# A change to a kernel

A Trainium2 kernel in raw Bass. Each change is traced through the code before it is run; then its result is given, and at the end why.

## The inputs

From the reference program:

~~~python
kernel_name = 'mk_gnn_resnorm_d2_gnn_r8_adb0f5'
~~~

The reference program's inputs, by name, type and shape:

~~~text
x: float32 [6250, 160]
src: int32 [106250]
dst: int32 [106250]
edge_attr_4: float32 [106250, 4]
edge_attr_64: float32 [106250, 64]
node_vec1: float32 [6250, 1]
L0_gnn_w_att: float32 [256, 1]
L0_gnn_b_att: float32 [1]
L0_gnn_d2t_w1: float32 [192, 256]
L0_gnn_d2t_b1: float32 [256]
L0_gnn_d2t_g1: float32 [256]
L0_gnn_d2t_be1: float32 [256]
L0_gnn_d2t_w2: float32 [256, 128]
L0_gnn_d2t_b2: float32 [128]
L0_gnn_d2t_g2: float32 [128]
L0_gnn_d2t_be2: float32 [128]
L0_gnn_t2d_w1: float32 [192, 256]
L0_gnn_t2d_b1: float32 [256]
L0_gnn_t2d_g1: float32 [256]
L0_gnn_t2d_be1: float32 [256]
L0_gnn_t2d_w2: float32 [256, 128]
L0_gnn_t2d_b2: float32 [128]
L0_gnn_t2d_g2: float32 [128]
L0_gnn_t2d_be2: float32 [128]
L0_gnn_node_w: float32 [256, 128]
L0_gnn_node_b: float32 [128]
L0_gnn_node_g: float32 [128]
L0_gnn_node_be: float32 [128]
L0_gnn_self_w: float32 [128, 128]
L0_gnn_self_b: float32 [128]
L0_gnn_self_g: float32 [128]
L0_gnn_self_be: float32 [128]
L1_gnn_wm000: float32 [64, 1, 64]
L1_gnn_wm011: float32 [64, 1, 32]
L1_gnn_wm101: float32 [32, 1, 32]
L1_gnn_wm110: float32 [32, 1, 64]
L1_gnn_lm0: float32 [64, 64]
L1_gnn_lm1: float32 [32, 32]
L1_gnn_wu000: float32 [64, 64, 64]
L1_gnn_wu011: float32 [64, 32, 32]
L1_gnn_wu101: float32 [32, 64, 32]
L1_gnn_wu110: float32 [32, 32, 64]
L1_gnn_lu0: float32 [64, 64]
L1_gnn_lu1: float32 [32, 32]
~~~

## The kernel

This version passes the check below. Parts that the changes do not touch are left out, as marked.

~~~python
from contextlib import ExitStack
from itertools import count
import concourse.bass as bass
from concourse import mybir
F32 = mybir.dt.float32
I32 = mybir.dt.int32
BF16 = mybir.dt.bfloat16
ALU = mybir.AluOpType
ACT = mybir.ActivationFunctionType
AX_X = mybir.AxisListType.X
RMAX = bass.bass_isa.ReduceOp.max
RADD = bass.bass_isa.ReduceOp.add
P = 128
N = 6250
NBLK = -(-N // P)
# ... lines 16 to 18 left out
D = 128
DX = 160
EA = 64
H = 256
BINS = 2 * NBLK
M0, M1 = 64, 32
CHUNK = 512
PER = CHUNK // P
CHUNKS = -(-E // CHUNK)
LAST = E - (CHUNKS - 1) * CHUNK
HALF = CHUNKS // 2
# ... lines 30 to 32 left out
STEP = 4
GROUPS = -(-((E + BINS * (P - 1)) // P + STEP - 1) // STEP) * STEP
STEPS = GROUPS // STEP
LOT = 4
LOTS = -(-STEPS // LOT)
SLOTS = LOTS * LOT * STEP
TABLE = 8 * P
# ... lines 40 to 45 left out
RW = 72
# ... lines 47 to 49 left out
QW = QEND - Q_X
# ... lines 51 to 56 left out
        self.trip, self.at = trip, at
    def back(self, lag):
        return Step(self.trip, self.at - lag)
    def n(self, per=1, plus=0):
        if self.trip is None:
            return self.at * per + plus
        return (self.trip * per if per != 1 else self.trip) + (self.at * per + plus)
    def turn(self, ring, per=1, plus=0):
# ... lines 65 to 68 left out
    def slot(self, ring):
        return self.at % ring
def pipeline(eng, total, unroll, stages):
    most = max(lag for lag, _ in stages)
    lead = -(-(most + unroll) // unroll) * unroll
    trips = (total - lead) // unroll
    def body(step):
        for lag, stage in stages:
            if step.trip is not None or 0 <= step.at - lag < total:
                stage(step.back(lag))
    for at in range(lead):
        body(Step(None, at))
    with eng.Fori(lead, lead + (trips - 1) * unroll + 1, unroll) as trip:
        for u in range(unroll):
            body(Step(trip, u))
    for at in range(lead + trips * unroll, total + most):
        body(Step(None, at))
class Waits:
    def __init__(self, eng, woken):
        self.eng, self.woken = eng, woken
    def wait_ge(self, sem, count):
        if isinstance(count, int):
            if count > 0:
                self.eng.wait_ge(sem, count)
        else:
            self.eng.wait_ge(sem, count)
            self.eng.sem_inc(self.woken, 1)
names = count()
def load_row(eng, row, n, most):
    regs = [eng.alloc_register(f"row_{next(names)}") for _ in range(n)]
    eng.load(regs, row)
    return [eng.snap(reg, donate=True, min_val=0, max_val=most) for reg in regs]
def build(nc, t, out):
    with ExitStack() as ctx:
        ctx.enter_context(nc.allow_non_contiguous_dma(reason="small weights and tables"))
        def sb(name, shape, dt=F32, into=ctx):
            return into.enter_context(nc.sbuf_tensor(name, shape, dt))
        def sem(name):
            return ctx.enter_context(nc.semaphore(name))
        woken = {e: sem(f"woken_{e}") for e in ("sp", "act", "dve", "pe", "pool")}
        dram = {
            "u": nc.dram_tensor("u_table", (2 * NPAD, H), F32).ap(),
            "x1": nc.dram_tensor("x1_table", (2 * NPAD, QROW), F32).ap(),
            "lines": nc.dram_tensor("edge_lines", (2, CHUNKS * CHUNK), BF16).ap(),
            "rec": nc.dram_tensor("records", (P * TABLE, RW), F32).ap(),
            "tab": nc.dram_tensor("group_table", (2, TABLE), I32).ap(),
            "dir": nc.dram_tensor("step_table", (1, TABLE // STEP), I32).ap(),
            "mix": nc.dram_tensor("mix_weights", (QW + DX, DX), F32).ap(),
        }
        x_s = sb("x_s", [P, NBLK, DX])
        ident = sb("ident", [P, P])
# ... lines 120 to 133 stand in the diff
                with nc.sbuf_tensor("pad_rec", [P, 16, RW], F32) as pad_rec:
                    spent = phase_node_tables(kit, first, pad_rec, records_clear, ab_s)
                    with nc.Block() as block:
                        @block.gpsimd
                        def _(pool):
# ... lines 139 to 153 stand in the diff
def lay_first_weights(nc, ctx):
    def sb(name, shape, dt=F32):
        return ctx.enter_context(nc.sbuf_tensor(name, shape, dt))
# ... lines 157 to 161 left out
        "rows": sb("rows", [P, 12, D]),
# ... lines 163 to 169 left out
def phase_node_tables(kit, w, pad_rec, records_clear, ab_s):
    nc, t, out, dram, woken, x_s, ident, iota_f, eps_s, zero_s, tab_s, dir_s, shift = kit
    spent = []
    with ExitStack() as ctx:
        def sb(name, shape, dt=F32):
            return ctx.enter_context(nc.sbuf_tensor("a_" + name, shape, dt))
        def ps(name, shape):
            return ctx.enter_context(nc.psum_tensor("a_" + name, shape, F32))
        def sem(name):
            spent.append(ctx.enter_context(nc.semaphore(name)))
            return spent[-1]
# ... lines 181 to 185 left out
        spread = sb("spread", [3, 2, 4, D])
        p_t = [ps(f"p_t{i}", [P, 512]) for i in range(2)]
        p_u = [ps(f"p_u{i}", [P, 512]) for i in range(2)]
# ... lines 189 to 191 left out
        x_staged, x_turned, xt_ready = sem("a_x_staged"), sem("a_x_turned"), sem("a_xt_ready")
        u_made, u_ready = sem("a_u_made"), sem("a_u_ready")
        u_stored = [sem(f"a_u_stored{i}") for i in range(4)]
        loads = []
# ... lines 196 to 310 left out
        def _(pe):
# ... lines 312 to 314 left out
            def turn(s):
                engine.wait_ge(x_staged, s.n(1, 1))
                if s.trip is not None or s.at >= 2:
                    engine.wait_ge(xt_ready, s.n(1, -1))
                nc.tensor.transpose(p_t[s.slot(2)][:, 0:P], xc[:, s.slot(4), :], ident[:, :]).then_inc(x_turned, 1)
            def product(s):
                h = s.slot(2)
                engine.wait_ge(xt_ready, s.n(1, 1))
# ... lines 323 to 326 left out
                nc.tensor.matmul(p_u[h][:, :], xtb, w["w1x"][:, :, :].rearrange("p d f -> p (d f)"), start=True,
                                 stop=True).then_inc(u_made, 1)
            pipeline(pe, NBLK, 4, [(1, product), (0, turn)])
# ... lines 330 to 342 stand in the diff
        ea4_s = sb("ea4_s", [P, CHUNKS, PER, 4])
# ... lines 344 to 354 left out
        with ExitStack() as c1:
# ... lines 356 to 384 left out
            tab_ready, tab_out, tab_in = sem("b_tab_ready"), sem("b_tab_out"), sem("b_tab_in")
            w_loaded, w_scaled, w_zeroed, w_laid = sem("w_loaded"), sem("w_scaled"), sem("w_zeroed"), sem("w_laid")
            with nc.Block() as block:
                @block.sync
                def _(sp):
                    sp.wait_ge(filled, 3)
                    full = (CHUNKS - 1) * CHUNK
                    for i, name in enumerate(("src", "dst")):
                        whole = t[name][0:HALF * CHUNK].rearrange("(q e) -> q e", q=HALF)
# ... lines 394 to 396 left out
                        sp.dma_start(src_i[i][HALF - 1:HALF, 1, 0:LAST], t[name][full:E].unsqueeze(0)).then_inc(loaded, 16)
# ... lines 398 to 403 left out
                    sp.dma_start(ea4_s[some:some + 1, CHUNKS - 1, 0:LAST - some * PER, :],
                                 ea4[full + some * PER:E, :].unsqueeze(0)).then_inc(ea4_in, 16)
                    sp.wait_ge(line_ready, 1)
                    for i in range(2):
                        sp.dma_start(dram["lines"][i].rearrange("(h q e) -> q h e", h=2, q=HALF), line[:, i, :, :])\
                            .then_inc(line_out, 16)
# ... lines 410 to 416 stand in the diff
                @block.gpsimd
                def _(pool):
                    G = nc.gpsimd
                    G.memset(tri_f[:, :], 1.0).then_inc(made, 1)
# ... lines 421 to 561 left out
        stage = sb("stage", [P, 4, PER, RW])
# ... lines 563 to 572 left out
        multiplied, reduced, limited = sem("s_multiplied"), sem("s_reduced"), sem("s_limited")
# ... lines 574 to 577 left out
        with nc.Block() as block:
# ... lines 579 to 680 left out
            def _(dve):
# ... lines 682 to 698 left out
                def multiply(s):
                    h = s.slot(2)
                    engine.wait_ge(looked, s.n(1, 1))
                    engine.wait_ge(ranked, s.n(1, 1))
                    V.tensor_tensor(sel[:, h, :, :], banks[:, h:h + 2, 0:PER * BINS], masks[:, s.slot(4), :, :], ALU.mult)\
                        .then_inc(multiplied, 1)
                def reduce(s):
                    h = s.slot(2)
                    engine.wait_ge(multiplied, s.n(1, 1))
                    V.reduce_sum(res[:, h, :], sel[:, h, :, :].rearrange("p k (j b) -> p (k j) b", b=BINS), axis=AX_X)\
                        .then_inc(reduced, 1)
# ... lines 710 to 753 left out
                V.tensor_scalar(stats[:, 8:10], stats[:, 2:4], -1.0, None, ALU.mult).then_inc(max_negated, 1)
                dve.wait_ge(log_done, 1)
                link(V.tensor_tensor(stats[:, 2:4], stats[:, 2:4], stats[:, 10:12], ALU.add))
                later = lmax[:, :, :].rearrange("p d e -> p (d e)")[:, 0:SLOTS]
                link(V.tensor_scalar(later, shift[:, :], stats[:, 3:4], None, ALU.mult))
# ... lines 759 to 764 stand in the diff
    c_msg = (M0 + M1) ** -0.5
    small = [("lm0", M0, M0, M0 ** -0.5), ("lm1", M1, M1, M1 ** -0.5), ("wm000", M0, M0, c_msg),
             ("wm101", M1, M1, c_msg), ("wm110", M1, M0, c_msg * 3.0 ** -0.5), ("lu0", M0, M0, M0 ** -0.5)]
    mix = dram["mix"]
    AV = 3 * M1
# ... lines 770 to 772 left out
    for i, (name, k, m, scale) in enumerate(small):
# ... lines 774 to 780 left out
    for i, (name, k, m, scale) in enumerate(small):
# ... lines 782 to 784 left out
    rows = (QW + DX) // 8
    for half in range(2):
# ... lines 787 to 792 left out
    for k in range(3):
        into = slice(k * M1, (k + 1) * M1)
        placed += [(rows_of(X + M0, k)[:, into], raw[0:M1, 1, 0:M1]),
# ... lines 796 to 798 left out
                   (mix[LIN + M0 + k * M1:LIN + M0 + (k + 1) * M1, M0:DX].rearrange("u (w k) -> k u w", k=3)[k],
# ... lines 800 to 802 left out
    act.wait_ge(w_laid, 16 * (2 + len(placed)))
# ... lines 804 to 816 stand in the diff
        turns, floors = sb("turns", [P, 2, LOT, T]), sb("floors", [P, 2, LOT, T])
# ... lines 818 to 840 left out
        h2_ready, summed, added = sem("e_h2_ready"), sem("e_summed"), sem("e_added")
# ... lines 842 to 999 left out
        def _(dve):
# ... lines 1001 to 1070 left out
            def shift2(s):
                d = direction(dve, s)
                engine.wait_ge(scaled2, s.n(1, 1))
                V.tensor_tensor(h2[:, s.slot(2), :, :], h2[:, s.slot(2), :, :],
                                rows[:, bass.ds(d * D + BE2 * D, D)].unsqueeze(1).to_broadcast([P, T, D]), ALU.add)\
                    .then_inc(shifted2, 1)
            def relu2(s):
                engine.wait_ge(shifted2, s.n(1, 1))
# ... lines 1079 to 1085 stand in the diff
                if j or s.trip is not None or s.at >= 1:
                    engine.wait_ge(added, s.n(T, j))
                into = acc[:, bass.ds(place[0][j], 1), :]
                V.tensor_tensor(into, into, p_sum[:, j * D:(j + 1) * D].unsqueeze(1), ALU.add).then_inc(added, 1)
# ... lines 1090 to 1094 left out
                add(s, 3)
# ... lines 1096 to 1102 stand in the diff
            return ctx.enter_context(nc.sbuf_tensor("n_" + name, shape, dt))
        def ps(name):
            return ctx.enter_context(nc.psum_tensor("n_" + name, [P, 512], F32))
        def sem(name):
            return ctx.enter_context(nc.semaphore(name))
        flow = sb("flow", [P, RING, 2, D])
        xb = sb("xb", [P, RING, DX])
# ... lines 1110 to 1129 left out
        block = ctx.enter_context(nc.Block())
        C = 7
# ... lines 1132 to 1137 stand in the diff
                    engine.wait_ge(mv_ready, s.n(1, 1 - RING))
                for i, base in enumerate((NBLK, 0)):
                    nc.gpsimd.tensor_copy(flow[:, r, i, :].unsqueeze(1), acc[:, bass.ds(s.n(1, base), 1), :])
                nc.gpsimd.tensor_copy(xb[:, r, :].unsqueeze(1), x_s[:, bass.ds(s.n(), 1), :]).then_inc(staged, 1)
            def keep(s):
                r = s.slot(RING)
                engine.wait_ge(x1_ready, s.n(1, 1))
                nc.gpsimd.tensor_copy(x_s[:, bass.ds(s.n(), 1), :], x1[:, r, M1:QROW].unsqueeze(1)).then_inc(kept, 1)
            pipeline(pool, NBLK, RING, [(3, keep), (0, stage)])
        @block.tensor
        def _(pe):
            engine = Waits(pe, woken["pe"])
            def turn(s):
# ... lines 1151 to 1253 left out
        def _(sp):
            engine = Waits(sp, woken["sp"])
            def store(s):
                r = s.slot(RING)
                engine.wait_ge(c_ready, s.n(1, 1))
                for d in range(2):
                    sp.dma_start(dram["x1"][bass.ds(s.n(P, d * NPAD), P), :], x1[:, r, :]).then_inc(stored[r], 16)
            pipeline(sp, NBLK, RING, [(0, store)])
# ... lines 1262 to 1268 stand in the diff
            return ctx.enter_context(nc.sbuf_tensor("m_" + name, shape, dt))
        def ps(name):
            return ctx.enter_context(nc.psum_tensor("m_" + name, [P, QW], F32))
        def sem(name):
            return ctx.enter_context(nc.semaphore(name))
        WINDOW, MLOT = HOLD * LOT, LOT
        rec = sb("rec", [P, WINDOW, T, RW])
# ... lines 1276 to 1286 stand in the diff
        def _(sp):
            engine = Waits(sp, woken["sp"])
            def load_lot(s):
                if s.slot(MLOT) == 0:
                    r = s.slot(WINDOW)
                    if s.trip is not None or s.at >= WINDOW:
                        engine.wait_ge(spread_done, s.n(1, MLOT - WINDOW))
                        engine.wait_ge(scaled, s.n(1, MLOT - WINDOW))
# ... lines 1295 to 1300 stand in the diff
            engine = Waits(pool, woken["pool"])
            def gather(s):
                r, g = s.slot(AHEAD), s.slot(WINDOW)
                if s.slot(MLOT) == 0:
                    engine.wait_ge(rec_in[g // MLOT], s.turn(WINDOW, 16, 16 + loads[g // MLOT]))
                if s.trip is not None or s.at >= AHEAD:
                    engine.wait_ge(summed, s.n(1, 1 - AHEAD))
# ... lines 1308 to 1314 left out
        def _(act):
            engine = Waits(act, woken["act"])
            def scale(s):
                r = s.slot(AHEAD)
                engine.wait_ge(x_in[r], s.turn(AHEAD, 16 * T, 16 * T + gathers[r]))
                for j in range(T):
                    last = nc.scalar.mul(q[:, r, j, Q_E0:Q_EC], q[:, r, j, Q_X:Q_E0], rec[:, s.slot(WINDOW), j, R_E0:R_E0 + 1])
                last.then_inc(scaled, 1)
# ... lines 1323 to 1338 left out
        def _(dve):
# ... lines 1340 to 1343 left out
            def spread(s):
                r = s.slot(AHEAD)
                engine.wait_ge(x_in[r], s.turn(AHEAD, 16 * T, 16 * T + gathers[r]))
# ... lines 1347 to 1351 left out
            def compare(s):
                if s.trip is not None or s.at >= RING:
                    engine.wait_ge(summed, s.n(1, 1 - RING))
                V.tensor_tensor(onehot[:, s.slot(RING), :, :], iota_f[:, :].unsqueeze(1).to_broadcast([P, T, P]),
# ... lines 1356 to 1363 stand in the diff
                add(s, 1)
            def add(s, j):
                if j or s.trip is not None or s.at >= 1:
                    engine.wait_ge(added, s.n(T, j))
                into = acc[:, bass.ds(place[0][j], 1), :]
# ... lines 1369 to 1375 stand in the diff
    QC = -(-QW // P)
# ... lines 1377 to 1382 stand in the diff
        def ps(name, cols=512):
            return ctx.enter_context(nc.psum_tensor("f_" + name, [P, cols], F32))
        def sem(name):
# ... lines 1386 to 1392 stand in the diff
        gb = sb("gb", [P, QW])
        x_t, x1_t = sb("x_t", [P, 4, P]), sb("x1_t", [P, 4, P])
        g_t = sb("g_t", [P, QC, P])
# ... lines 1396 to 1416 stand in the diff
        bn_done, mv_ready, dev_ready = sem("f_bn_done"), sem("f_mv_ready"), sem("f_dev_ready")
# ... lines 1418 to 1432 stand in the diff
        first = [(mix_w[0:min(P, QW - c * P), c, :], dram["mix"][c * P:min((c + 1) * P, QW), :]) for c in range(QC)]
        first += [(lin_w[0:M0, 0, :], dram["mix"][QW:QW + M0, :]), (lin_w[0:AV, 1, :], dram["mix"][QW + M0:QW + DX, :])]
        loads += first
        block = ctx.enter_context(nc.Block())
# ... lines 1437 to 1453 left out
        def _(pool):
            engine = Waits(pool, woken["pool"])
            G = nc.gpsimd
# ... lines 1457 to 1467 left out
            def outer_product(s):
# ... lines 1469 to 1479 left out
                term(outer2, 1).then_inc(outer_step, 1)
                engine.wait_ge(outer_step, s.n(3, 1))
                G.tensor_tensor(outer, outer, outer2, ALU.add).then_inc(outer_step, 1)
                engine.wait_ge(outer_step, s.n(3, 2))
# ... lines 1484 to 1491 stand in the diff
            M = nc.tensor.matmul
            pe.wait_ge(arranged, ARRANGED)
            def turn(s):
# ... lines 1495 to 1503 left out
            def aggregate(s):
                engine.wait_ge(gt_ready, s.n(1, 1))
                for c in range(QC):
                    last = M(p_g[:, 0:DX], g_t[:, c, :], mix_w[:, c, :], start=(c == 0), stop=(c == QC - 1))
                last.then_inc(agg_done, 1)
# ... lines 1509 to 1531 stand in the diff
                    engine.wait_ge(ot_ready, s.n(2, q))
                for i in range(4):
                    last = nc.tensor.transpose(p_o[:, i * P:(i + 1) * P], outer[:, (4 * q + i) * P:(4 * q + i + 1) * P],
                                               ident[:, :])
                last.then_inc(o_turned, 1)
            def linear(s):
# ... lines 1538 to 1543 stand in the diff
                M(p_m[:, 0:DX], x1_t[:, s.slot(4), :], lin_w[:, 1, :], start=False, stop=False, skip_group_check=True)
# ... lines 1545 to 1564 stand in the diff
                engine.wait_ge(g_turned, s.n(1, 1))
                A.copy(x_t[:, s.slot(4), :], p_x[:, 0:P])
                A.copy(x1_t[0:AV, s.slot(4), :], p_x[0:AV, P:2 * P]).then_inc(xt_ready, 1)
                A.copy(g_t[:, :, :].rearrange("p c n -> p (c n)"), p_g[:, :]).then_inc(gt_ready, 1)
            def copy_agg(s):
# ... lines 1570 to 1581 stand in the diff
                    engine.wait_ge(linear_done, s.n())
                A.copy(o_t[:, 4 * q:4 * q + 4, :].rearrange("p c n -> p (c n)"), p_o[:, :]).then_inc(ot_ready, 1)
            def deviation(s):
                h = s.slot(2)
                engine.wait_ge(mv_ready, s.n(1, 1))
                A.activation(dev[:, h, :], mv[:, h, 1:2], ACT.Sqrt, bias=eps_s[:, 0:1]).then_inc(dev_ready, 1)
            def finish(s):
                h, r = s.slot(2), s.slot(4)
                engine.wait_ge(off_ready, s.n(1, 1))
# ... lines 1591 to 1598 stand in the diff
            V = nc.vector
# ... lines 1600 to 1607 stand in the diff
            V.scalar_tensor_tensor(out=lin_w[0:M0, 0, 0:M0], in0=ident[0:M0, 0:M0], scalar=2.0,
                                   in1=lin_w[0:M0, 0, 0:M0], op0=ALU.mult, op1=ALU.add).then_inc(arranged, 1)
            vectors = lin_w[0:AV, 1, M0:DX].rearrange("p (u k) -> p k u", k=3)
            V.scalar_tensor_tensor(out=vectors, in0=ident[0:AV, 0:AV].rearrange("p (k u) -> p k u", k=3), scalar=2.0,
# ... lines 1612 to 1651 stand in the diff
                V.bn_stats(bn[:, h, :], p_m[:, 0:DX]).then_inc(bn_done, 1)
                engine.wait_ge(bn_done, s.n(1, 1))
                V.bn_aggr(mv[:, h, :], bn[:, h, :]).then_inc(mv_ready, 1)
            def invert(s):
                h = s.slot(2)
                engine.wait_ge(dev_ready, s.n(1, 1))
                V.reciprocal(inv[:, h, :], dev[:, h, :]).then_inc(inv_done, 1)
# ... lines 1659 to 1668 stand in the diff
    from concourse import mybir as _mybir
# ... lines 1670 to 1682 left out
~~~

## The check

Each version is built for the chip and then run in the instruction-level simulator with its race detector on. The run must end, and the outputs must be finite and agree with the reference within bounds. A version can fail by a data race, a semaphore race, a deadlock, NaN or inf, wrong values, a read of memory that it has not written, or a refusal by the build. The simulator fills memory that was never written with NaN and refuses most reads of bytes that still belong to an earlier tile.

## Change 1, to the kernel above

~~~diff
--- before.py
+++ after.py
@@ -120,14 +120,15 @@
         iota_f = sb("iota_f", [P, P])
         eps_s = sb("eps_s", [P, 1])
         zero_s = sb("zero_s", [P, 1])
-        tab_s = sb("tab_s", [1, 2, TABLE], I32)
-        dir_s = sb("dir_s", [1, TABLE // STEP], I32)
-        shift = sb("shift", [P, SLOTS])
-        kit = (nc, t, out, dram, woken, x_s, ident, iota_f, eps_s, zero_s, tab_s, dir_s, shift)
+        whole = (nc, t, out, dram, woken, x_s, ident, iota_f, eps_s, zero_s)
         rec_in = [sem(f"rec_in{i}") for i in range(AHEAD)]
         rows_in = [sem(f"rows_in{i}") for i in range(AHEAD)]
         records_clear = sem("records_clear")
         with ExitStack() as c:
+            dir_s = sb("dir_s", [1, TABLE // STEP], I32, c)
+            shift = sb("shift", [P, SLOTS], F32, c)
+            tab_s = sb("tab_s", [1, TABLE], I32, c)
+            kit = whole + (tab_s, dir_s, shift)
             first = lay_first_weights(nc, c)
             with ExitStack() as c1:
                 ab_s = c1.enter_context(nc.sbuf_tensor("ab_s", [P, NBLK, 2], F32))
@@ -139,15 +140,15 @@
                             pool.wait_ge(records_clear, 16)
                             for spent_sem in spent:
                                 pool.sem_clear(spent_sem)
-                phase_sort(kit, first, ab_s)
+                spent = phase_sort(kit, first, ab_s)
             with ExitStack() as c2:
                 acc = c2.enter_context(nc.sbuf_tensor("flow_sum", [P, BINS, D], F32))
-                phase_first_edges(kit, first, acc, rec_in, rows_in)
-                phase_first_nodes(kit, first, acc)
+                spent += phase_first_edges(kit, first, acc, rec_in, rows_in)
+                phase_first_nodes(kit, first, acc, spent)
         with ExitStack() as c:
             acc = c.enter_context(nc.sbuf_tensor("mix_sum", [P, NBLK, QW], F32))
-            phase_second_edges(kit, acc, rec_in, rows_in)
-            phase_second_nodes(kit, acc)
+            phase_second_edges(whole, acc, rec_in, rows_in)
+            phase_second_nodes(whole, acc)
 ROWS = ["d2t_b2", "t2d_b2", "d2t_g2", "t2d_g2", "d2t_be2", "t2d_be2", "node_b", "self_b", "node_g", "self_g",
         "node_be", "self_be"]
 B2, G2, BE2, NSB, NSG, NSBE = 0, 2, 4, 6, 8, 10
@@ -330,13 +331,15 @@
     return spent
 def phase_sort(kit, w, ab_s):
     nc, t, out, dram, woken, x_s, ident, iota_f, eps_s, zero_s, tab_s, dir_s, shift = kit
+    spent = []
     with ExitStack() as ctx:
         def sb(name, shape, dt=F32, into=ctx):
             return into.enter_context(nc.sbuf_tensor("b_" + name, shape, dt))
         def ps(name, cols):
             return ctx.enter_context(nc.psum_tensor("b_" + name, [P, cols], F32))
         def sem(name):
-            return ctx.enter_context(nc.semaphore(name))
+            spent.append(ctx.enter_context(nc.semaphore(name)))
+            return spent[-1]
         vals = sb("vals", [P, CHUNKS, 2, PER, 2], BF16)
         locs = sb("locs", [P, TILES, 2])
         col_out = sb("col_out", [P, TILES], I32)
@@ -410,7 +413,7 @@
                     sp.wait_ge(tab_ready, 1)
                     sp.dma_start(dram["tab"].rearrange("c (s p) -> p c s", p=P), tab_i[:, :, :]).then_inc(tab_out, 16)
                     sp.wait_ge(tab_out, 16)
-                    sp.dma_start(tab_s[:, :, :], dram["tab"].unsqueeze(0)).then_inc(tab_in, 16)
+                    sp.dma_start(tab_s[:, :], dram["tab"][0:1, :]).then_inc(tab_in, 16)
                     sp.wait_ge(tab_in, 16)
                     sp.wait_ge(line_out, 32)
                     sp.wait_ge(ea4_in, 48)
@@ -759,6 +762,7 @@
                 link(V.tensor_scalar(shift[:, :], shift[:, :], -1.0, 1.0, ALU.mult, ALU.add))
                 link(V.scalar_tensor_tensor(out=shift[:, :], in0=shift[:, :], scalar=stats[:, 2:3], in1=later,
                                             op0=ALU.mult, op1=ALU.add))
+    return spent
 def lay_mix_weights(kit, act, raw, raw2, eye, w_loaded, w_scaled, w_zeroed, w_laid, zeros):
     nc, t, out, dram, woken, x_s, ident, iota_f, eps_s, zero_s, tab_s, dir_s, shift = kit
     L = "L1_gnn_"
@@ -804,13 +808,15 @@
 def phase_first_edges(kit, w, acc, rec_in, u_in):
     nc, t, out, dram, woken, x_s, ident, iota_f, eps_s, zero_s, tab_s, dir_s, shift = kit
     T = STEP
+    spent = []
     with ExitStack() as ctx:
         def sb(name, shape, dt=F32):
             return ctx.enter_context(nc.sbuf_tensor("e_" + name, shape, dt))
         def ps(name, cols=512):
             return ctx.enter_context(nc.psum_tensor("e_" + name, [P, cols], F32))
         def sem(name):
-            return ctx.enter_context(nc.semaphore(name))
+            spent.append(ctx.enter_context(nc.semaphore(name)))
+            return spent[-1]
         WINDOW = HOLD * LOT
         rec = sb("rec", [P, WINDOW, T, RW])
         index = rec[:, :, :, :].bitcast(I32)
@@ -1079,7 +1085,7 @@
                 V.tensor_scalar(h2[:, s.slot(2), :, :], h2[:, s.slot(2), :, :], 0.0, None, ALU.max).then_inc(h2_ready, 1)
             place = {}
             def add0(s):
-                place[0] = load_row(dve, tab_s[0:1, 0, bass.ds(s.n(T), T)], T, BINS - 1)
+                place[0] = load_row(dve, tab_s[0:1, bass.ds(s.n(T), T)], T, BINS - 1)
                 engine.wait_ge(summed, s.n(1, 1))
                 add(s, 0)
             def add(s, j):
@@ -1096,7 +1102,8 @@
             pipeline(dve, STEPS, WINDOW, [(10, invert2), (3, turn_lot), (10, norm2), (6, variance1), (5, floor_lot),
                                           (11, add0), (10, shift2), (11, add1), (5, join), (11, add2), (7, invert1),
                                           (7, compare), (11, add3), (10, relu2), (7, norm1)])
-def phase_first_nodes(kit, w, acc):
+    return spent
+def phase_first_nodes(kit, w, acc, spent):
     nc, t, out, dram, woken, x_s, ident, iota_f, eps_s, zero_s, tab_s, dir_s, shift = kit
     with ExitStack() as ctx:
         def sb(name, shape, dt=F32):
@@ -1132,6 +1139,8 @@
         @block.gpsimd
         def _(pool):
             engine = Waits(pool, woken["pool"])
+            for spent_sem in spent:
+                pool.sem_clear(spent_sem)
             def stage(s):
                 r = s.slot(RING)
                 if s.trip is not None or s.at >= RING:
@@ -1262,7 +1271,7 @@
             for r in range(RING):
                 engine.wait_ge(stored[r], 32 * len(range(r, NBLK, RING)))
 def phase_second_edges(kit, acc, rec_in, x_in):
-    nc, t, out, dram, woken, x_s, ident, iota_f, eps_s, zero_s, tab_s, dir_s, shift = kit
+    nc, t, out, dram, woken, x_s, ident, iota_f, eps_s, zero_s = kit
     T = 2
     with ExitStack() as ctx:
         def sb(name, shape, dt=F32):
@@ -1276,11 +1285,12 @@
         index = rec[:, :, :, :].bitcast(I32)
         q = sb("q", [P, AHEAD, T, QEND])
         onehot = sb("onehot", [P, RING, T, P])
+        tab_s = sb("tab", [1, TABLE], I32)
         p_q = [ps(f"p_q{i}") for i in range(RING * T)]
         loads = [16 * len(range(r, LOTS, HOLD)) for r in range(HOLD)]
         gathers = [16 * STEP * len(range(r, STEPS, RING)) if r < RING else 0 for r in range(AHEAD)]
         cleared, spread_done, scaled = sem("m_cleared"), sem("m_spread"), sem("m_scaled")
-        summed, added = sem("m_summed"), sem("m_added")
+        summed, added, tab_in = sem("m_summed"), sem("m_added"), sem("m_tab_in")
         block = ctx.enter_context(nc.Block())
         PAIRS = GROUPS // T
         @block.sync
@@ -1295,6 +1305,7 @@
                     sp.dma_start(rec[:, r:r + MLOT, :, :].rearrange("p s t w -> p (s t) w"),
                                  dram["rec"].rearrange("(p g) w -> p g w", p=P)[:, bass.ds(s.n(T), MLOT * T), :])\
                         .then_inc(rec_in[r // MLOT], 16)
+            sp.dma_start(tab_s[:, :], dram["tab"][1:2, :]).then_inc(tab_in, 16)
             pipeline(sp, PAIRS, WINDOW, [(0, load_lot)])
         @block.gpsimd
         def _(pool):
@@ -1356,8 +1367,9 @@
                                 rec[:, s.slot(WINDOW), :, R_LOC1:R_LOC1 + 1].to_broadcast([P, T, P]),
                                 ALU.is_equal).then_inc(spread_done, 1)
             place = {}
+            dve.wait_ge(tab_in, 16)
             def add0(s):
-                place[0] = load_row(dve, tab_s[0:1, 1, bass.ds(s.n(T), T)], T, NBLK - 1)
+                place[0] = load_row(dve, tab_s[0:1, bass.ds(s.n(T), T)], T, NBLK - 1)
                 engine.wait_ge(summed, s.n(1, 1))
                 add(s, 0)
             def add1(s):
@@ -1369,7 +1381,7 @@
                 V.tensor_tensor(into, into, p_q[s.slot(RING) * T + j][:, :].unsqueeze(1), ALU.add).then_inc(added, 1)
             pipeline(dve, PAIRS, WINDOW, [(6, add0), (3, spread), (6, add1), (3, compare)])
 def phase_second_nodes(kit, acc):
-    nc, t, out, dram, woken, x_s, ident, iota_f, eps_s, zero_s, tab_s, dir_s, shift = kit
+    nc, t, out, dram, woken, x_s, ident, iota_f, eps_s, zero_s = kit
     F0, F1 = M0 * M0 + M1 * M1, 2 * M0 * M1
     c0, c1 = F0 ** -0.5, F1 ** -0.5
     inv3_ = 3.0 ** -0.5
@@ -1377,6 +1389,7 @@
     AV = 3 * M1
     XB = M0 + DX
     HALF = M1 // 2
+    TABLES = ((1, 0), (0, 0), (0, 1), (1, 1))
     with ExitStack() as ctx:
         def sb(name, shape, dt=F32):
             return ctx.enter_context(nc.sbuf_tensor("f_" + name, shape, dt))
@@ -1386,7 +1399,7 @@
             return ctx.enter_context(nc.semaphore(name))
         mix_w = sb("mix_w", [P, QC, DX])
         lin_w = sb("lin_w", [P, 2, DX])
-        w00 = sb("w00", [P, 4, 8, M0])
+        w00 = sb("w00", [P, 4, 8 * M0])
         w1 = sb("w1", [P, 2, HALF, M1])
         w110 = sb("w110", [P, M1 * M1 // P, M0])
         xb = sb("xb", [P, 4, XB])
@@ -1396,21 +1409,25 @@
         agg = sb("agg", [P, 2, DX])
         a_t = sb("a_t", [P, 2, P])
         o_t = sb("o_t", [P, M1 * M1 // P, P])
-        scratch = sb("scratch", [P, 5, M1 * M1])
-        flat = scratch[:, :, :].rearrange("p a b -> p (a b)")
         MW = 3 * HALF * M1
-        m = [flat[:, i * MW:(i + 1) * MW] for i in range(2)]
-        outer, outer2 = scratch[:, 3, :], scratch[:, 4, :]
-        red, red2 = sb("red", [P, 2, DX]), sb("red2", [P, 2, AV])
+        m_s = sb("m", [P, 2, MW])
+        m = [m_s[:, i, :] for i in range(2)]
+        outer_s = sb("outer", [P, 2, M1 * M1])
+        outer, outer2 = outer_s[:, 0, :], outer_s[:, 1, :]
+        prod = sb("prod", [P, 2, M0 // 2, M0])
+        red, red2, red3 = sb("red", [P, 2, DX]), sb("red2", [P, 2, AV]), sb("red3", [P, 2, M0])
         fin = sb("fin", [P, 4, DX])
         bn, mv, dev = sb("bn", [P, 2, 6]), sb("mv", [P, 2, 2]), sb("dev", [P, 2, 1])
         inv, off = sb("inv", [P, 2, 1]), sb("off", [P, 2, 1])
         p_x, p_g, p_o, p_m = ps("p_x"), ps("p_g"), ps("p_o"), ps("p_m")
-        p_b = [ps(f"p_b{i}", 1024) for i in range(2)]
+        p_u = [ps(f"p_u{i}") for i in range(2)]
+        p_b = [ps(f"p_b{i}") for i in range(2)]
         loaded, zeroed, arranged = sem("f_loaded"), sem("f_zeroed"), sem("f_arranged")
         staged, g_turned, xt_ready = sem("f_staged"), sem("f_g_turned"), sem("f_xt_ready")
         gt_ready, agg_done, agg_ready = sem("f_gt_ready"), sem("f_agg_done"), sem("f_agg_ready")
         a_turned, at_ready = sem("f_a_turned"), sem("f_at_ready")
+        units_full, scaled, halved = sem("f_units_full"), sem("f_scaled"), sem("f_halved")
+        sum_a, sum_b = sem("f_sum_a"), sem("f_sum_b")
         tables_full, multiplied, reduced = sem("f_tables_full"), sem("f_multiplied"), sem("f_reduced")
         outer_step, outer_ready = sem("f_outer_step"), sem("f_outer_ready")
         o_turned, ot_ready, linear_done = sem("f_o_turned"), sem("f_ot_ready"), sem("f_linear_done")
@@ -1418,15 +1435,13 @@
         inv_done, off_ready, fin_ready = sem("f_inv_done"), sem("f_off_ready"), sem("f_fin_ready")
         stored = [sem(f"f_stored{i}") for i in range(4)]
         L = "L1_gnn_"
-        PRODUCTS = 8
-        PAIRS = 6
-        raw00 = flat[:, 0:M0 * M0]
-        raw1 = scratch[:, 4, :]
+        UNITS, PRODUCTS = 8, 4
+        raw1 = outer2
         ARRANGED = 7
         loads = []
         for half in range(2):
             rows = slice(half * M0, (half + 1) * M0)
-            loads.append((raw00[rows, :], t[L + "wu000"].rearrange("u v w -> u (v w)")))
+            loads.append((w00[rows, :, :], t[L + "wu000"].rearrange("u (k two v) w -> two u k (v w)", two=2, v=8)[1 - half]))
         loads.append((raw1[0:M0, :], t[L + "wu011"].rearrange("u v w -> u (v w)")))
         loads.append((raw1[M0:P, :].rearrange("v (u w) -> v u w", u=M1), t[L + "wu101"].rearrange("u v w -> v u w")))
         loads.append((w110[:, :, :], t[L + "wu110"].rearrange("u v w -> (u v) w").rearrange("(c k) w -> k c w", k=P)))
@@ -1484,8 +1499,14 @@
                 term(outer2, 2).then_inc(outer_step, 1)
                 engine.wait_ge(outer_step, s.n(3, 3))
                 G.tensor_tensor(outer, outer, outer2, ALU.add).then_inc(outer_ready, 1)
+            def halve(s, half):
+                engine.wait_ge(scaled, s.n(UNITS, 4 * half + 4))
+                Q = M0 // 4
+                G.tensor_tensor(prod[:, half, 0:Q, :], prod[:, half, 0:Q, :], prod[:, half, Q:2 * Q, :], ALU.add)\
+                    .then_inc(halved, 1)
             pool.wait_ge(arranged, ARRANGED)
-            pipeline(pool, NBLK, 4, [(0, stage), (1, outer_product)])
+            pipeline(pool, NBLK, 4, [(2, lambda s: halve(s, 1)), (0, stage), (1, outer_product),
+                                     (1, lambda s: halve(s, 0))])
         @block.tensor
         def _(pe):
             engine = Waits(pe, woken["pe"])
@@ -1509,23 +1530,25 @@
             def turn_a(s):
                 engine.wait_ge(agg_ready, s.n(1, 1))
                 nc.tensor.transpose(p_x[:, 3 * P:4 * P], agg[:, s.slot(2), DX - P:DX], ident[:, :]).then_inc(a_turned, 1)
-            def tables(s, pair):
-                h = s.slot(2)
-                if pair == 0:
+            def unit(s, k):
+                rows = slice((1 - k % 2) * M0, (2 - k % 2) * M0)
+                if k == 0:
                     engine.wait_ge(xt_ready, s.n(1, 1))
-                if pair == 4:
+                if k >= 2 or s.trip is not None or s.at >= 1:
+                    engine.wait_ge(scaled, s.n(UNITS, k - 1))
+                M(p_u[k % 2][:, :], x_t[rows, s.slot(4), :], w00[rows, k // 2, :], start=True, stop=True)\
+                    .then_inc(units_full, 1)
+            def table(s, i):
+                h, (second, half) = s.slot(2), TABLES[i]
+                rows = slice(second * M0, (second + 1) * M0)
+                if i == 0:
+                    engine.wait_ge(xt_ready, s.n(1, 1))
                     engine.wait_ge(at_ready, s.n(1, 1))
-                if pair >= 2 or s.trip is not None or s.at >= 1:
-                    freed = pair - 1 if pair >= 2 else (6, 8)[pair] - PRODUCTS
-                    engine.wait_ge(multiplied, s.n(PRODUCTS, freed))
-                b = p_b[pair % 2]
-                for half in range(2):
-                    rows = slice(half * M0, (half + 1) * M0)
-                    if pair < 4:
-                        lhs, rhs = x_t[rows, s.slot(4), :], w00[rows, pair, :, :].rearrange("p w v -> p (w v)")
-                    else:
-                        lhs, rhs = (x_t[rows, s.slot(4), :], a_t[rows, h, :])[half], w1[rows, pair - 4, :, :].rearrange("p w v -> p (w v)")
-                    M(b[:, half * 512:(half + 1) * 512], lhs, rhs, start=True, stop=True).then_inc(tables_full, 1)
+                if i >= 2 or s.trip is not None or s.at >= 1:
+                    engine.wait_ge(multiplied, s.n(PRODUCTS, i - 1))
+                lhs = (x_t[rows, s.slot(4), :], a_t[rows, h, :])[second]
+                M(p_b[i % 2][:, :], lhs, w1[rows, half, :, :].rearrange("p w v -> p (w v)"), start=True, stop=True)\
+                    .then_inc(tables_full, 1)
             def turn_outer(s, q):
                 engine.wait_ge(outer_ready, s.n(1, 1))
                 if q or s.trip is not None or s.at >= 1:
@@ -1538,6 +1561,8 @@
                 h = s.slot(2)
                 engine.wait_ge(ot_ready, s.n(2, 2))
                 engine.wait_ge(reduced, s.n(PRODUCTS, PRODUCTS))
+                engine.wait_ge(sum_a, s.n(1, 1))
+                engine.wait_ge(sum_b, s.n(1, 1))
                 if s.trip is not None or s.at >= 1:
                     engine.wait_ge(fin_ready, s.n())
                 M(p_m[:, 0:DX], x_t[0:M0, s.slot(4), :], lin_w[0:M0, 0, :], start=True, stop=False, skip_group_check=True)
@@ -1545,20 +1570,22 @@
                 for i in range(M1 * M1 // P):
                     M(p_m[:, 0:M0], o_t[:, i, :], w110[:, i, :], start=False, stop=False, skip_group_check=True)
                 M(p_m[:, 0:DX], ident[:, :], red[:, h, :], start=False, stop=False, skip_group_check=True)
+                M(p_m[:, 0:M0], ident[:, :], red3[:, h, :], start=False, stop=False, skip_group_check=True)
                 M(p_m[:, M0:DX], ident[:, :], red2[:, h, :], start=False, stop=True, skip_group_check=True)\
                     .then_inc(linear_done, 1)
-            pipeline(pe, NBLK, 4, [(1, lambda s: tables(s, 0)), (1, lambda s: tables(s, 1)),
-                                   (1, lambda s: tables(s, 2)), (1, lambda s: tables(s, 3)),
-                                   (1, lambda s: tables(s, 4)), (0, turn), (1, lambda s: tables(s, 5)),
-                                   (0, aggregate), (2, linear), (0, turn_a), (1, lambda s: turn_outer(s, 0)),
-                                   (1, lambda s: turn_outer(s, 1))])
+            def units(*ks):
+                return [(1, lambda s, k=k: unit(s, k)) for k in ks]
+            def tables(*them):
+                return [(1, lambda s, i=i: table(s, i)) for i in them]
+            pipeline(pe, NBLK, 4, units(0, 1) + tables(0, 1) + units(2) + [(0, turn)] + units(3, 4) + tables(2) +
+                     [(0, aggregate)] + tables(3) + [(0, turn_a)] + units(5) + [(2, linear)] + units(6) +
+                     [(1, lambda s: turn_outer(s, 0))] + units(7) + [(1, lambda s: turn_outer(s, 1))])
         @block.scalar
         def _(act):
             engine = Waits(act, woken["act"])
             A = nc.scalar
             act.wait_ge(loaded, 16 * len(loads))
-            A.mul(w00[M0:P, :, :, :], raw00[M0:P, :].rearrange("p (v b t e) -> p t b e v", v=M0, b=4, t=2)[:, 1],
-                  c0).then_inc(arranged, 1)
+            A.mul(w00[M0:P, :, :], w00[M0:P, :, :], c0).then_inc(arranged, 1)
             A.mul(w1[M0:P, :, :, :], raw1[M0:P, :].rearrange("p (u h w) -> p h w u", u=M1, h=2), c1)\
                 .then_inc(arranged, 1)
             def copies(s):
@@ -1570,12 +1597,23 @@
                 h = s.slot(2)
                 engine.wait_ge(agg_done, s.n(1, 1))
                 if s.trip is not None or s.at >= 2:
-                    engine.wait_ge(reduced, s.n(PRODUCTS, -PRODUCTS))
+                    engine.wait_ge(multiplied, s.n(PRODUCTS, -PRODUCTS))
                     engine.wait_ge(outer_ready, s.n(1, -1))
                 A.copy(agg[:, h, :], p_g[:, 0:DX]).then_inc(agg_ready, 1)
             def copy_a(s):
                 engine.wait_ge(a_turned, s.n(1, 1))
                 A.copy(a_t[M0:P, s.slot(2), :], p_x[M0:P, 3 * P:4 * P]).then_inc(at_ready, 1)
+            def scale(s, k):
+                if k == 0:
+                    engine.wait_ge(agg_ready, s.n(1, 1))
+                if k % 4 == 0 and (s.trip is not None or s.at >= 1):
+                    engine.wait_ge((sum_a, sum_b)[k // 4], s.n())
+                engine.wait_ge(units_full, s.n(UNITS, k + 1))
+                for i in range(8):
+                    v = AV + 8 * k + i
+                    last = A.mul(prod[:, k // 4, 8 * (k % 4) + i, :], p_u[k % 2][:, i * M0:(i + 1) * M0],
+                                 agg[:, s.slot(2), v:v + 1])
+                last.then_inc(scaled, 1)
             def copy_outer(s, q):
                 engine.wait_ge(o_turned, s.n(2, q + 1))
                 if not q and (s.trip is not None or s.at >= 1):
@@ -1591,8 +1629,11 @@
                 engine.wait_ge(stored[r], s.turn(4, 16))
                 A.activation(fin[:, r, :], p_m[:, 0:DX], ACT.Identity, bias=off[:, h, :], scale=inv[:, h, :])\
                     .then_inc(fin_ready, 1)
-            pipeline(act, NBLK, 4, [(0, copies), (0, copy_agg), (0, copy_a), (1, lambda s: copy_outer(s, 0)),
-                                    (1, lambda s: copy_outer(s, 1)), (2, deviation), (2, finish)])
+            def scales(*ks):
+                return [(1, lambda s, k=k: scale(s, k)) for k in ks]
+            pipeline(act, NBLK, 4, scales(0, 1, 2) + [(0, copies)] + scales(3) + [(0, copy_agg)] + scales(4, 5) +
+                     [(0, copy_a)] + scales(6) + [(2, deviation), (1, lambda s: copy_outer(s, 0))] + scales(7) +
+                     [(2, finish), (1, lambda s: copy_outer(s, 1))])
         @block.vector
         def _(dve):
             engine = Waits(dve, woken["dve"])
@@ -1600,8 +1641,7 @@
             V.memset(x1_t[:, :, :], 0.0)
             V.memset(lin_w[:, :, :], 0.0).then_inc(zeroed, 1)
             dve.wait_ge(loaded, 16 * len(loads))
-            V.tensor_scalar(w00[0:M0, :, :, :], raw00[0:M0, :].rearrange("p (v b t e) -> p t b e v", v=M0, b=4, t=2)[:, 0],
-                            c0, None, ALU.mult).then_inc(arranged, 1)
+            V.tensor_scalar(w00[0:M0, :, :], w00[0:M0, :, :], c0, None, ALU.mult).then_inc(arranged, 1)
             V.tensor_scalar(w1[0:M0, :, :, :], raw1[0:M0, :].rearrange("p (v h w) -> p h w v", v=M1, h=2), c1, None,
                             ALU.mult).then_inc(arranged, 1)
             V.tensor_scalar(w110[:, :, :], w110[:, :, :], c0 * inv3_, None, ALU.mult).then_inc(arranged, 1)
@@ -1612,40 +1652,32 @@
                                    in1=vectors, op0=ALU.mult, op1=ALU.add).then_inc(arranged, 1)
             dve.wait_ge(arranged, ARRANGED)
             def multiply(s, i):
-                h = s.slot(2)
+                h, (second, half) = s.slot(2), TABLES[i]
                 if i == 0:
                     engine.wait_ge(agg_ready, s.n(1, 1))
                 if i >= 2 or s.trip is not None or s.at >= 1:
                     engine.wait_ge(reduced, s.n(PRODUCTS, i - 1))
-                pair = i if i < 4 else 4 + (i - 4) // 2
-                engine.wait_ge(tables_full, s.n(2 * PAIRS, 2 * pair + 2))
-                b, into = p_b[pair % 2], m[i % 2]
-                if i < 4:
-                    ins = V.tensor_tensor(into[:, 0:1024].rearrange("p (w v) -> p w v", v=M0),
-                                          b[:, :].rearrange("p (w v) -> p w v", v=M0),
-                                          agg[:, h, AV:DX].unsqueeze(1).to_broadcast([P, 16, M0]), ALU.mult)
-                else:
-                    half = i % 2
-                    c = (agg[:, h, 0:AV], xb[:, s.slot(4), P:XB])[half].rearrange("p (k v) -> p k v", k=3)
-                    ins = V.tensor_tensor(into.rearrange("p (k w v) -> p k w v", k=3, v=M1),
-                                          b[:, half * 512:(half + 1) * 512].rearrange("p (w v) -> p w v", v=M1)
-                                          .unsqueeze(1).to_broadcast([P, 3, HALF, M1]),
-                                          c.unsqueeze(2).to_broadcast([P, 3, HALF, M1]), ALU.mult)
-                ins.then_inc(multiplied, 1)
+                engine.wait_ge(tables_full, s.n(PRODUCTS, i + 1))
+                c = (agg[:, h, 0:AV], xb[:, s.slot(4), P:XB])[second].rearrange("p (k v) -> p k v", k=3)
+                V.tensor_tensor(m[i % 2].rearrange("p (k w v) -> p k w v", k=3, v=M1),
+                                p_b[i % 2][:, :].rearrange("p (w v) -> p w v", v=M1)
+                                .unsqueeze(1).to_broadcast([P, 3, HALF, M1]),
+                                c.unsqueeze(2).to_broadcast([P, 3, HALF, M1]), ALU.mult).then_inc(multiplied, 1)
             def reduce(s, i):
-                h = s.slot(2)
+                h, (second, half) = s.slot(2), TABLES[i]
                 if i == 0 and (s.trip is not None or s.at >= 2):
                     engine.wait_ge(linear_done, s.n(1, -1))
                 engine.wait_ge(multiplied, s.n(PRODUCTS, i + 1))
-                if i < 4:
-                    ins = V.reduce_sum(red[:, h, i * 16:(i + 1) * 16],
-                                       m[i % 2][:, 0:1024].rearrange("p (w v) -> p w v", v=M0), axis=AX_X)
-                else:
-                    half, w = i % 2, (i - 4) // 2 * HALF
-                    into = (red[:, h, M0:DX], red2[:, h, :])[half].rearrange("p (w k) -> p k w", k=3)
-                    ins = V.reduce_sum(into[:, :, w:w + HALF],
-                                       m[half].rearrange("p (k w v) -> p k w v", k=3, v=M1), axis=AX_X)
-                ins.then_inc(reduced, 1)
+                w = half * HALF
+                into = (red[:, h, M0:DX], red2[:, h, :])[second].rearrange("p (w k) -> p k w", k=3)
+                V.reduce_sum(into[:, :, w:w + HALF], m[i % 2].rearrange("p (k w v) -> p k w v", k=3, v=M1),
+                             axis=AX_X).then_inc(reduced, 1)
+            def sum_units(s, half):
+                h = s.slot(2)
+                engine.wait_ge(halved, s.n(2, half + 1))
+                V.reduce_sum((red[:, h, 0:M0], red3[:, h, :])[half],
+                             prod[:, half, 0:M0 // 4, :].rearrange("p v w -> p w v"), axis=AX_X)\
+                    .then_inc((sum_a, sum_b)[half], 1)
             def spread(s):
                 h = s.slot(2)
                 engine.wait_ge(linear_done, s.n(1, 1))
@@ -1659,10 +1691,13 @@
                 engine.wait_ge(inv_done, s.n(1, 1))
                 V.scalar_tensor_tensor(out=off[:, h, :], in0=mv[:, h, 0:1], scalar=-1.0, in1=inv[:, h, :],
                                        op0=ALU.mult, op1=ALU.mult).then_inc(off_ready, 1)
-            def both(i):
-                return [(1, lambda s: multiply(s, i)), (1, lambda s: reduce(s, i - 1))]
-            pipeline(dve, NBLK, 4, [(1, lambda s: multiply(s, 0))] + both(1) + both(2) + both(3) + both(4) + both(5) +
-                     both(6) + [(2, spread)] + both(7) + [(2, invert), (1, lambda s: reduce(s, 7))])
+            def multiplies(*them):
+                return [(1, lambda s, i=i: multiply(s, i)) for i in them]
+            def reduces(*them):
+                return [(1, lambda s, i=i: reduce(s, i)) for i in them]
+            pipeline(dve, NBLK, 4, multiplies(0, 1) + reduces(0) + [(2, lambda s: sum_units(s, 1))] + reduces(1) +
+                     multiplies(2, 3) + [(2, spread)] + reduces(2) + [(2, invert), (1, lambda s: sum_units(s, 0))] +
+                     reduces(3))
 def kernel(**inputs):
     import numpy as _np
     import concourse.bacc as _bacc
~~~

### Trace

1. Hunks in order.
 - `build`: `tab_s` shrinks to `[1, TABLE]`. With `dir_s` and `shift` it moves into scope `c`. `whole` holds ten names, `kit` thirteen.
 - `phase_sort` and `phase_first_edges` return their semaphores as `spent`; Pool clears them at the start of `phase_first_nodes`' block.
 - Sort loads `dram["tab"][0:1, :]`; `add0` indexes one row.
 - Second edges: own `tab_s`, new `tab_in`, a load of `dram["tab"][1:2, :]`, a DVE wait.
 - Second nodes, buffers: `w00` is loaded directly; `m_s`, `outer_s`, `prod` and `red3` are new; PSUM is `p_u` ×2 and `p_b` ×2, one bank each; semaphores `units_full`, `scaled`, `halved`, `sum_a`, `sum_b`.
 - Second nodes, work: the wu000 path becomes PE `unit`, ACT `scale`, Pool `halve`, DVE `sum_units`; `table`/`multiply`/`reduce` drop to four per block; the pipeline orders of Pool, PE, ACT and DVE change.

2. Table rows. Sort writes all of `dram["tab"]`, then `sp.wait_ge(tab_out, 16)` before its load, so both rows are in DRAM. Second edges loads row 1 under `tab_in`, and `dve.wait_ge(tab_in, 16)` stands before the pipeline holding `load_row`. Shapes are `[1, 1024]` on both sides. The index `bass.ds(s.n(T), T)` matches two dimensions. Written before read.

3. Kit unpacking. `phase_second_edges` and `phase_second_nodes` unpack ten names and get `whole`; the others unpack thirteen and get `kit`, in the order `tab_s, dir_s, shift`. `lay_mix_weights` takes thirteen. The printed second-phase lines use neither `dir_s` nor `shift`.

4. Could `sem_clear` hit a live semaphore? The clears run after `phase_first_nodes` has taken its own semaphores, unlike the earlier clear, which sits in its own block. If a freed number were handed out at once, a clear could wipe a live count. But in the kernel before the change `phase_sort` freed its semaphores uncleared, and `phase_first_edges` then took its own and waited on them from zero. Immediate reuse would have broken those waits, so just-freed numbers are evidently not next. Sort's and edges' numbers come after fresh and older freed ones. The allocator itself is not printed, so some risk stays. Both phases' blocks close before the clears, and the printed gathers and record loads use `rec_in` and `rows_in`, which are not in `spent`.

5. `w00` layout. `u (k two v) w -> two u k (v w)` with two=2, v=8 gives k=4. Rows 0:64 take two=1, rows 64:128 take two=0. Unit k uses `rows = slice((1 - k % 2) * M0, ...)` and `w00[rows, k // 2, :]`. k=0: rows 64:128, two=0, v=0..7. k=1: rows 0:64, v=8..15. k=7: rows 0:64, index 3, v=3·16+8=56..63. `scale` uses column `AV + 8*k + i`: 96 for the first, 159 for the last, inside DX=160. The old `x_t` halves both met wu000, so either half holds x0. Values agree.

6. Setup. `arranged` is still incremented by two `w00`, two `w1`, one `w110` and two `lin_w` writes: 7. The `w00` scaling is in place after `loaded`. `raw1` aliases `outer2`, 1024 columns; Pool waits `arranged` before writing it.

7. PSUM. Four single banks plus `p_u` ×2 and `p_b` ×2 make 8. `p_u[0]` gets only rows 64:128 and `p_u[1]` only rows 0:64, so row tiles do not share a bank there. `p_b[0]` gets rows 64 (i=0), then rows 0 (i=2). The Trainium skill's PSUM page warns that two row tiles in one bank collide if concurrent. Table 2 waits `multiplied` ≥ 4s+1, so multiply 0 has read table 0's finished output. Table 0 of the next block waits 4s−1, through i=2; table 1 waits 4s. Serialised.

8. `unit` against `scale`. k=2 waits scaled 8s+1 (scale 0 done); k=0 with s≥1 waits 8s−1 (previous k=6); k=1 waits 8s. `scale` waits units_full 8s+k+1. Only the last of eight muls increments; the Trainium skill's TensorE page gives ACT as strict FIFO. PSUM in, `[P,1]` scale operand from SBUF: legal.

9. `prod`. Half 0 is written by k=0..3, v slots 0..31. `halve` waits 8s+4 or 8s+8 and adds 16:32 onto 0:16, all SBUF, so legal on Pool. Pool order is halve(at−2,1), then halve(at−1,0), giving halved 2s+2, then 2(s+1)+1; `sum_units` waits half+1 past 2s. Rewriting is held by `sum_a` or `sum_b` ≥ s at k=0 and k=4. `red` and `red3` rewrites follow reduce(s,0), which waits linear_done s−1, so linear(s−2) has read that slot. `linear` waits both sums and adds `red3` into `p_m[:, 0:M0]`.

10. `agg` reuse. `copy_agg` now waits multiplied 4(s−1), all of block s−2; the scales of s−2 are covered because scale(s−1, 1), ahead of it on ACT, waits `units_full` for unit(s−1, 1), which waited scaled 8(s−1); outer_ready covers Pool. The ACT read after ACT write in `scale` waits `agg_ready`.

11. Does `turn` overwrite `p_x` under copy_a? Table 0 at lag 1 waits at_ready for block at−1 and stands before turn(at). Closed. `aggregate` and `turn_a` keep their gt_ready and agg_ready waits.

12. Deadlock, middle trip at=20. PE units 0,1 need old scales. Tables 0,1 need copy_a(19), done in trip 19. Unit 2 needs scale 0, which needs sum_a for 18, in DVE's trip 19. turn(20) lets ACT copies(20) run, then scale 3 after unit 3. Table 2 needs multiply 0. copy_agg(20) follows aggregate; turn_a follows; unit 5 needs scale 3. linear(18) needs sum_b(18), after reduce(19,0) on DVE, whose halve(18,1) needs scale 7 of trip 19. Unit 6 needs scale 4, which needs that sum_b. turn_outer 0, unit 7, copy_outer 0 and scale 7 follow. spread(18) follows linear(18); deviation follows scale 6; invert, then sum_a(19), whose halve(19,0) needs only scale 3. No cycle. Trip 0 runs only lag-0 stages; the first-block guards skip the negative waits. Trips 49 and 50 drain lags 1 and 2.

13. Products: `c` picks agg vectors for second=0 and `xb` for second=1; `red` and `red2` match; w = half·16. multiply 2 waits reduced 4s+1, so m[0] is free.

14. SBUF: `scratch` 20480 bytes becomes 36864, offset by about 9 KiB from `tab_s` and `dir_s` plus `shift`. QW is not printed, so the total cannot be formed; `p_g` at 512 columns bounds QW at 512, and the visible sum stays just below 208 KiB even then.

15. Weighing: no certain fault was found. The riskiest access is Pool's late `sem_clear`, closed only by the reuse argument of step 4; next is `prod`, closed by `engine.wait_ge((sum_a, sum_b)[k // 4], s.n())`. Unseen `stage` waits and the SBUF total remain. A pass is forecast.

Verdict before the run: it passes the check (chance of passing: 80 in 100).

### Result

The version passed the check. It also gave the right result on a Trainium2 chip.

## Why change 1 passed

A near version was refused by the build:

~~~text
AssertionError: ran out of SBUF while allocating tensor f_fin (dt.float32[128, 4, 160]); need 2560B, have 160B (base=229184, top=229344)
  line 1706, in kernel: build(nc, args, out)
  line 151, in build: phase_second_nodes(whole, acc)
  line 1410, in phase_second_nodes: fin = sb("fin", [P, 4, DX])
  line 1386, in sb: return ctx.enter_context(nc.sbuf_tensor("f_" + name, shape, dt))
~~~

From that version to this one (the hunks that bear on the fault; 8 others are left out):

~~~diff
--- before.py
+++ after.py
@@ -121,6 +121,5 @@
         eps_s = sb("eps_s", [P, 1])
         zero_s = sb("zero_s", [P, 1])
-        tab_s = sb("tab_s", [1, TABLE], I32)
-        whole = (nc, t, out, dram, woken, x_s, ident, iota_f, eps_s, zero_s, tab_s)
+        whole = (nc, t, out, dram, woken, x_s, ident, iota_f, eps_s, zero_s)
         rec_in = [sem(f"rec_in{i}") for i in range(AHEAD)]
         rows_in = [sem(f"rows_in{i}") for i in range(AHEAD)]
@@ -129,5 +128,6 @@
             dir_s = sb("dir_s", [1, TABLE // STEP], I32, c)
             shift = sb("shift", [P, SLOTS], F32, c)
-            kit = whole + (dir_s, shift)
+            tab_s = sb("tab_s", [1, TABLE], I32, c)
+            kit = whole + (tab_s, dir_s, shift)
             first = lay_first_weights(nc, c)
             with ExitStack() as c1:
@@ -1264,5 +1272,5 @@
                 engine.wait_ge(stored[r], 32 * len(range(r, NBLK, RING)))
 def phase_second_edges(kit, acc, rec_in, x_in):
-    nc, t, out, dram, woken, x_s, ident, iota_f, eps_s, zero_s, tab_s = kit
+    nc, t, out, dram, woken, x_s, ident, iota_f, eps_s, zero_s = kit
     T = 2
     with ExitStack() as ctx:
@@ -1278,4 +1286,5 @@
         q = sb("q", [P, AHEAD, T, QEND])
         onehot = sb("onehot", [P, RING, T, P])
+        tab_s = sb("tab", [1, TABLE], I32)
         p_q = [ps(f"p_q{i}") for i in range(RING * T)]
         loads = [16 * len(range(r, LOTS, HOLD)) for r in range(HOLD)]
@@ -1373,5 +1382,5 @@
             pipeline(dve, PAIRS, WINDOW, [(6, add0), (3, spread), (6, add1), (3, compare)])
 def phase_second_nodes(kit, acc):
-    nc, t, out, dram, woken, x_s, ident, iota_f, eps_s, zero_s, tab_s = kit
+    nc, t, out, dram, woken, x_s, ident, iota_f, eps_s, zero_s = kit
     F0, F1 = M0 * M0 + M1 * M1, 2 * M0 * M1
     c0, c1 = F0 ** -0.5, F1 ** -0.5
~~~

The tight place is SBUF in `phase_second_nodes`. It now holds `m_s`, `outer_s` and `prod` (12288 + 8192 + 16384 = 36864 bytes per partition) where `scratch` held 20480, plus 512 for `red3`.

The line that keeps it legal is `tab_s = sb("tab_s", [1, TABLE], I32, c)`, with `whole` left at ten names. The table dies with scope `c`. The second row of `dram["tab"]` goes into `tab_s = sb("tab", [1, TABLE], I32)` inside `phase_second_edges`, which is freed before the last phase.

The near version allocated `tab_s` at the level of the whole build. TABLE is 1024, so it cost 4096 bytes on every partition, although the tile has one row. The message gives base 229184 and top 229344: `fin` needs 2560, has 160, and is 2400 short. Without the 4096 the base is likely 225088, `fin` ends at 227648 and 1696 remain. The five small tensors after it need 88 bytes before padding.

The data is also right: row 1 is loaded under `tab_in`, and `dve.wait_ge(tab_in, 16)` precedes the first `load_row`. The rule, that a tensor takes space while its scope is open and must end below the top, comes from the message and the code.

The trace in hindsight. Step 14 touched the deciding place but did not show the sum behind its bound. The printed tensors at QW = 512 come to 211168 bytes, against 212992 for 208 KiB, so "just below 208 KiB" holds, by under 2 KiB.



Step 15 put `sem_clear` first, while the near version's run shows that space was the closest limit. Step 4 closed the clears by a guess about an allocator that is not printed. The pass shows that no live count was lost in this build, not what the allocator does. QW and the unseen waits of `stage` were left open; the pass settles that they do no harm here.

To carry over. When a change enlarges one phase's buffers, add up in bytes what is still live there, including tables from outer scopes that the phase never reads; a `[1, n]` tensor costs its full row on every partition.
